# A change to a kernel

A Trainium2 kernel in raw Bass. Each change is traced through the code before it is run; then its result is given, and at the end why.

## The inputs

From the reference program:

~~~python
kernel_name = 'mk_dlrm_tower_d1_rec_r8_e1ff2c'
~~~

The reference program's inputs, by name, type and shape:

~~~text
r_bottom_mlp_out: float32 [512, 128]
ids: int32 [512, 27]
tbl_0: float32 [125000, 128]
tbl_1: float32 [12500, 128]
tbl_2: float32 [1000, 128]
tbl_3: float32 [1000, 128]
tbl_4: float32 [1250, 128]
tbl_5: float32 [1250, 128]
tbl_6: float32 [12500, 128]
tbl_7: float32 [12500, 128]
tbl_8: float32 [1250, 128]
tbl_9: float32 [12500, 128]
tbl_10: float32 [1000, 128]
tbl_11: float32 [1000, 128]
tbl_12: float32 [1000, 128]
tbl_13: float32 [12500, 128]
tbl_14: float32 [1000, 128]
tbl_15: float32 [1000, 128]
tbl_16: float32 [1250, 128]
tbl_17: float32 [1000, 128]
tbl_18: float32 [12500, 128]
tbl_19: float32 [1250, 128]
tbl_20: float32 [1000, 128]
tbl_21: float32 [1000, 128]
tbl_22: float32 [1250, 128]
tbl_23: float32 [12500, 128]
tbl_24: float32 [12500, 128]
tbl_25: float32 [1000, 128]
tbl_26: float32 [1000, 128]
W_top1: float32 [607, 512]
b_top1: float32 [512]
W_top2: float32 [512, 256]
b_top2: float32 [256]
W_top3: float32 [256, 1]
~~~

## The kernel

This version passes the check below.

~~~python
from contextlib import ExitStack
from itertools import combinations
import concourse.bass as bass
from concourse import mybir
F32 = mybir.dt.float32
F16 = mybir.dt.float16
I16 = mybir.dt.int16
F32R = mybir.dt.float32r
I32 = mybir.dt.int32
ALU = mybir.AluOpType
ACT = mybir.ActivationFunctionType
P = 128
QUAD = 32
PER_GRAM = P // QUAD
N_ONE_HOT = 9
N_LATE = 2
LATE_FROM = 2
WARM_UP = (20, 14)
TABLE_RING = 5
TABLE_K = 8
ACT_BLOCKS = (1, 2)
LOW_PARTS = 4
IN_FLIGHT = 2
ONE_HOT_ROWS = 2048
SIDE = 2
TOGETHER = 1
def pair_slots(feat):
    cols = feat - 1
    tiles = 3
    extra = cols - 2 * tiles * PER_GRAM
    short = [extra + 1 + tiles * (PER_GRAM - 1 - r) for r in range(PER_GRAM)]
    long = [cols + 1 - tiles * (PER_GRAM - r) for r in range(PER_GRAM)]
    free_row = [min(long[r] + tiles - 1, QUAD - 1 - (short[r] + tiles - 1)) for r in range(PER_GRAM)]
    free_row[-1] = QUAD - (short[-1] + tiles - 1)
    extra_row = free_row[-1] - extra
    assert extra >= 0 and cols < QUAD
    for r in range(PER_GRAM):
        assert free_row[r] >= long[r] + tiles - 1 and free_row[r] + short[r] + tiles - 1 <= QUAD - (r < PER_GRAM - 1)
    assert extra_row >= long[-1] + extra - 1
    return tiles, extra, short, long, free_row, extra_row
def plan_tables(vocab):
    least = min(vocab)
    small = [f for f in range(len(vocab)) if vocab[f] == least and least % TABLE_K == 0 and least < ONE_HOT_ROWS]
    def runs_without(one_hot):
        runs = []
        for f in range(len(vocab)):
            if f in one_hot:
                continue
            if runs and runs[-1][-1] == f - 1 and len(runs[-1]) < 4:
                runs[-1].append(f)
            else:
                runs.append([f])
        return runs
    choices = [(fs, late) for fs in combinations(small, N_ONE_HOT)
               for late in combinations([f for f in small if f not in fs], N_LATE)]
    one_hot, late = min(choices, key=lambda c: len(runs_without(c[0])) + len(runs_without(c[0] + c[1])))
    return one_hot, late, runs_without(one_hot), runs_without(one_hot + late)
def dlrm_tower_kernel(nc, bottom_t, ids, ids_t, tables, w1_ab, w1_tiles, w2, b2, w3, out):
    B, FEAT = ids.shape
    D = bottom_t.shape[0]
    N1, N2 = w2.shape
    CHUNKS = B // P
    COLS = FEAT - 1
    TILES, EXTRA, SHORT, LONG, FREE_ROW, EXTRA_ROW = pair_slots(FEAT)
    STAGE = EXTRA + TILES
    GROUPS = P // PER_GRAM
    GSTEP = QUAD * TOGETHER
    PER_BANK = 512 // GSTEP
    BANKS = 4
    GRAM_ROWS = QUAD * (TOGETHER - 1) + COLS
    K1 = N1 // P
    BANK = 512
    one_hot, late, early_runs, late_runs = plan_tables([t.shape[0] for t in tables])
    loaded = one_hot + late
    N_ALL = len(loaded)
    LATE_COL = LATE_FROM * P
    act_blocks = [ACT_BLOCKS[n % 2] * (n < N_ONE_HOT) for n in range(N_ALL)]
    ACT_HOT_BY = [sum(act_blocks[:n + 1]) for n in range(N_ALL)]
    DVE_HOT_BY = [(n + 1) * TABLE_K - ACT_HOT_BY[n] for n in range(N_ALL)]
    LAST = CHUNKS - 1
    sizes = [[16, 16]] * LAST + [[8, 8, 8, 8]]
    gram_units, banks_used = [], 0
    for c in range(CHUNKS):
        for u, n in enumerate(sizes[c]):
            gram_units.append((c, sum(sizes[c][:u]), n, banks_used % BANKS * PER_BANK))
            banks_used += -(-n // PER_BANK)
    UNITS_BY = [sum(len(sizes[b]) for b in range(c + 1)) for c in range(CHUNKS)]
    runs = [list(early_runs if c < LATE_FROM else late_runs) for c in range(CHUNKS)]
    end_run = runs[LAST].pop()
    runs[LAST] += [end_run[:-1], end_run[-1:]]
    RUNS = [len(runs[c]) for c in range(CHUNKS)]
    LATE_RUNS = [2 * (c == LAST) for c in range(CHUNKS)]
    BETWEEN = [3, 2, 0]
    AFTER_DENSE1 = UNITS_BY[LAST] - 2
    EARLY_RUNS = min(N_ONE_HOT - 1, RUNS[0])
    DVE_LATER = max(N_ONE_HOT - 4, 0)
    slot = {f: i for i, f in enumerate(f for run in runs[0] for f in run)}
    TBL_ROWS = tables[one_hot[0]].shape[0]
    TP = TBL_ROWS // TABLE_K
    TP16 = TP // 16 * 16
    pt_order = [(c, i) for c in range(CHUNKS) for i in range(RUNS[c])]
    with ExitStack() as ctx:
        def sb(name, shape, dt=F32):
            return ctx.enter_context(nc.sbuf_tensor(name, shape, dt))
        def ps(name, shape):
            return ctx.enter_context(nc.psum_tensor(name, shape, F32))
        def sem(name):
            return ctx.enter_context(nc.semaphore(name))
        ids_sb = sb("ids_sb", [P, CHUNKS * FEAT], I32)
        ids_b = sb("ids_b", [P, TABLE_RING, B], I16)
        row_i = sb("row_i", [P, TABLE_K], I32)
        row_f = sb("row_f", [P, TABLE_K])
        tbl = sb("tbl", [P, TABLE_RING, TABLE_K, D])
        high = sb("high", [P, 2, TABLE_K, D], F32R)
        low = sb("low", [P, 2, TABLE_K, D], F32R)
        hot = sb("hot", [P, 2, TABLE_K, B], F32R)
        away = sb("away", [P, B])
        rows = sb("rows", [P, 2, len(slot), D])
        ET = sb("ET", [P, CHUNKS, P // SIDE, QUAD, SIDE])
        Z = sb("Z", [P, 2, 2 * STAGE, P])
        W1Z = sb("W1Z", [P, TILES, N1])
        W1A_B = sb("W1A_B", [P, 2, N1])
        W1AB = sb("W1AB", [P, N1])
        W2S = sb("W2S", [P, K1, N2])
        W3S = sb("W3S", [P, N2])
        b2_sb = sb("b2_sb", [P, N2])
        ident = sb("ident", [P, P])
        ones = sb("ones", [1, P])
        warm = sb("warm", [P, P], F16)
        botT = sb("botT", [P, CHUNKS, P])
        H1T = sb("H1T", [P, K1, P])
        H2 = sb("H2", [P, N2])
        prod = sb("prod", [P, N2])
        y = sb("y", [P, CHUNKS])
        pT = [ps(f"pT{i}", [P, BANK]) for i in range(2)]
        pG = ps("pG", [P, BANKS * PER_BANK * GSTEP])
        pH = ps("pH", [P, K1 * P])
        pF = ps("pF", [P, N2])
        spare_use = (LAST, RUNS[LAST] - 2)
        pH_last = pT[pt_order.index(spare_use) % 2]
        ids_in = sem("ids_in")
        tbl_in = [sem(f"tbl_in_{n}") for n in range(N_ALL)]
        ids_b_in = [sem(f"ids_b_in_{n}") for n in range(N_ALL)]
        bot_in = sem("bot_in")
        w1ab_in = sem("w1ab_in")
        weights_in = sem("weights_in")
        w1z_in = sem("w1z_in")
        rows_in = [[sem(f"rows_in_{c}_{i}") for i in range(RUNS[c])] for c in range(CHUNKS)]
        ident_zero = sem("ident_zero")
        ident_done = sem("ident_done")
        row_i_done = sem("row_i_done")
        row_f_done = sem("row_f_done")
        high_done = sem("high_done")
        low_done = sem("low_done")
        hot_done = sem("hot_done")
        away_done = sem("away_done")
        hot_act_done = sem("hot_act_done")
        looked_up = sem("looked_up")
        lookup_moved = sem("lookup_moved")
        pads_done = sem("pads_done")
        w1ab_done = sem("w1ab_done")
        transposed = sem("transposed")
        et_act = sem("et_act")
        et_dve = sem("et_dve")
        grams = sem("grams")
        z_act = sem("z_act")
        z_dve = sem("z_dve")
        packed = sem("packed")
        packed_pool = sem("packed_pool")
        packed_act = sem("packed_act")
        warm_done = sem("warm_done")
        dense1 = sem("dense1")
        z_zeroed = sem("z_zeroed")
        ones_done = sem("ones_done")
        h1_done = sem("h1_done")
        dense2 = sem("dense2")
        h2_done = sem("h2_done")
        y_done = sem("y_done")
        out_done = sem("out_done")
        block = ctx.enter_context(nc.Block())
        def mover(i):
            return (et_dve, et_act)[i % 2]
        def moved_until(c, i):
            return sum(len(range(i % 2, RUNS[b], 2)) for b in range(c)) + i // 2 + 1
        def transposed_until(c, i):
            return sum(RUNS[:c]) + i + 1
        def units_of(c):
            return range(UNITS_BY[c] - len(sizes[c]), UNITS_BY[c])
        def unit_before(k):
            _, _, n, at = gram_units[k]
            return max((j for j in range(k) if gram_units[j][3] < at + n and at < gram_units[j][3] + gram_units[j][2]), default=None)
        def columns(n):
            return slice(LATE_COL if n >= N_ONE_HOT else 0, B)
        def lookup_bank(n):
            if n >= N_ONE_HOT:
                return pF[:, 0:B - LATE_COL]
            return pG[:, n % 2 * (BANKS // 2) * BANK:n % 2 * (BANKS // 2) * BANK + B]
        def pack(eng, c, r):
            n = SHORT[r] + TILES - 1
            return eng.dma_start(Z[QUAD * r + FREE_ROW[r]:QUAD * r + FREE_ROW[r] + n, c % 2, STAGE + EXTRA:2 * STAGE, :],
                                 Z[QUAD * r:QUAD * r + n, c % 2, EXTRA:STAGE, :])
        def pack_extra(eng, c):
            at = P - QUAD
            return eng.dma_start(Z[at + EXTRA_ROW:at + EXTRA_ROW + EXTRA, c % 2, STAGE + EXTRA:STAGE + 2 * EXTRA, :],
                                 Z[at:at + EXTRA, c % 2, 0:EXTRA, :])
        @block.sync
        def _(sp):
            sp.dma_start(ids_sb[:, :], ids.rearrange("(p c) f -> p (c f)", c=CHUNKS)).then_inc(ids_in, 16)
            for n, f in enumerate(loaded):
                if n >= TABLE_RING:
                    sp.wait_ge(hot_done, DVE_HOT_BY[n - TABLE_RING])
                    sp.wait_ge(away_done, ACT_HOT_BY[n - TABLE_RING])
                    sp.wait_ge(low_done, (n - TABLE_RING + 1) * LOW_PARTS)
                elif n >= IN_FLIGHT:
                    sp.wait_ge(tbl_in[n - IN_FLIGHT], 32)
                elif n:
                    sp.wait_ge(ids_b_in[n - 1], 16)
                at = columns(n)
                sp.dma_start(ids_b[:, n % TABLE_RING, at], ids_t[f:f + 1, at].to_broadcast([P, at.stop - at.start])
                             ).then_inc(ids_b_in[n], 16)
                t = tables[f].rearrange("(p k) d -> p k d", k=TABLE_K)
                sp.dma_start(tbl[0:TP16, n % TABLE_RING, :, :], t[0:TP16, :, :]).then_inc(tbl_in[n], 16)
                sp.dma_start(tbl[TP16:TP, n % TABLE_RING, :, :], t[TP16:TP, :, :]).then_inc(tbl_in[n], 16)
            sp.wait_ge(tbl_in[N_ALL - 1], 32)
            sp.dma_start(W1A_B[:, :, :], w1_ab).then_inc(w1ab_in, 16)
            sp.dma_start(botT[:, :, :], bottom_t.rearrange("d (c p) -> d c p", c=CHUNKS)).then_inc(bot_in, 16)
            sp.wait_ge(w1ab_in, 16)
            sp.dma_start(W1Z[:, :, :], w1_tiles).then_inc(w1z_in, 16)
            sp.dma_start(b2_sb[:, :], b2.rearrange("(a n) -> a n", a=1).to_broadcast([P, N2])).then_inc(weights_in, 16)
            sp.dma_start(W2S[:, :, :], w2.rearrange("(k p) n -> p k n", p=P)).then_inc(weights_in, 16)
            sp.dma_start(W3S[:, :], w3.rearrange("n a -> a n").to_broadcast([P, N2])).then_inc(weights_in, 16)
            for c in range(CHUNKS):
                sp.wait_ge(z_dve, UNITS_BY[c])
                sp.wait_ge(z_act, UNITS_BY[c])
                for r in range(PER_GRAM if c < LAST else PER_GRAM // 2):
                    pack(sp, c, r).then_inc(packed, 16)
                if c < LAST:
                    pack_extra(sp, c).then_inc(packed, 16)
            sp.wait_ge(y_done, CHUNKS)
            sp.dma_start(out.rearrange("(p c) a -> p (c a)", c=CHUNKS), y[:, :]).then_inc(out_done, 16)
            sp.wait_ge(out_done, 16)
        @block.gpsimd
        def _(pool):
            pool.wait_ge(ident_zero, 1)
            pool.affine_select(out=ident[:, :], in_=ident[:, :], compare_op=ALU.not_equal, fill=1.0,
                               base=0, pattern=[[-1, P]], channel_multiplier=1).then_inc(ident_done, 1)
            pool.iota(row_i[:, :], pattern=[[1, TABLE_K]], base=0, channel_multiplier=TABLE_K).then_inc(row_i_done, 1)
            pool.wait_ge(ids_in, 16)
            for c in range(CHUNKS):
                for i, run in enumerate(runs[c]):
                    if c >= 2:
                        pool.wait_ge(transposed, transposed_until(c - 2, max(
                            j for j, before in enumerate(runs[c - 2]) if set(before) & set(run))))
                    for f in run:
                        pool.indirect_dma_start(
                            out=rows[:, c % 2, slot[f], :], out_offset=None, in_=tables[f][:, :],
                            in_offset=bass.IndirectOffsetOnAxis(ap=ids_sb[:, c * FEAT + f:c * FEAT + f + 1], axis=0),
                        ).then_inc(rows_in[c][i], 16)
            pool.wait_ge(z_dve, UNITS_BY[LAST])
            pool.wait_ge(z_act, UNITS_BY[LAST])
            pack(pool, LAST, PER_GRAM - 1).then_inc(packed_pool, 16)
        def move_run(engine_copy, eng, c, i):
            eng.wait_ge(transposed, transposed_until(c, i))
            f0, n = runs[c][i][0], len(runs[c][i])
            engine_copy(ET[:, c, :, f0:f0 + n, :].rearrange("d q f a -> d f q a"),
                        pT[pt_order.index((c, i)) % 2][:, 0:n * P].rearrange("d (f q a) -> d f q a", q=P // SIDE, a=SIDE)
                        ).then_inc(mover(i), 1)
        def move_gram(engine_copy, eng, k, half, moved):
            c, g0, count, at_bank = gram_units[k]
            eng.wait_ge(grams, k + 1)
            if c >= 2 and g0 == 0:
                eng.wait_ge(dense1, c - 1)
            at = g0 * PER_GRAM
            for s in (2 * half, 2 * half + 1):
                for r in range(PER_GRAM):
                    n = TILES + EXTRA * (r == PER_GRAM - 1)
                    by = LONG[r] - SHORT[r]
                    at_col = at_bank * GSTEP + COLS * (s % TOGETHER) + SHORT[r] + TILES - n - 1
                    corner = pG[QUAD * s:QUAD * s + COLS, at_col:at_col + 1]
                    to = Z[QUAD * r:QUAD * r + COLS, c % 2, :, at:at + count * PER_GRAM
                           ].rearrange("m (g t) (j s a) -> m g t j s a", g=2, s=PER_GRAM, a=SIDE)
                    of = bass.AP(tensor=corner.tensor, offset=corner.offset,
                                 ap=[corner.ap[0], [by, 2], [1, n], [SIDE * GSTEP, count // SIDE], [GSTEP, SIDE]])
                    last = engine_copy(to[:, :, STAGE - n:STAGE, :, s, :], of)
            last.then_inc(moved, 1)
        @block.scalar
        def _(act):
            def make_high(n):
                act.wait_ge(tbl_in[n], 32)
                if n >= 2:
                    act.wait_ge(looked_up, n - 1)
                nc.scalar.copy(high[0:TP, n % 2, :, :], tbl[0:TP, n % TABLE_RING, :, :]).then_inc(high_done, 1)
            def one_hot_blocks(n):
                act.wait_ge(ids_b_in[n], 16)
                if n == 0:
                    act.wait_ge(row_f_done, 1)
                for k in range(TABLE_K - act_blocks[n], TABLE_K):
                    made = ACT_HOT_BY[n] - (TABLE_K - k)
                    if made:
                        act.wait_ge(hot_act_done, made)
                    nc.scalar.activation(away[0:TP, :], ids_b[0:TP, n % TABLE_RING, :], ACT.Abs, scale=-1.0,
                                         bias=row_f[0:TP, k:k + 1]).then_inc(away_done, 1)
                    act.wait_ge(away_done, made + 1)
                    if n >= 2:
                        act.wait_ge(looked_up, n - 1)
                    nc.scalar.activation(hot[0:TP, n % 2, k, :], away[0:TP, :],
                                         ACT.Relu, scale=-1.0, bias=1.0).then_inc(hot_act_done, 1)
            def move_lookup(n):
                act.wait_ge(looked_up, n + 1)
                nc.scalar.copy(ET[:, columns(n).start // P:CHUNKS, :, loaded[n], :].rearrange("d c q a -> d (c q) a"),
                               lookup_bank(n).rearrange("d (q a) -> d q a", a=SIDE)).then_inc(lookup_moved, 1)
            def zero_pads():
                nc.scalar.memzero(ET[:, :, :, FEAT:QUAD, :].rearrange("d c q f a -> d (c q) (f a)")).then_inc(pads_done, 1)
            zero_pads()
            make_high(0)
            one_hot_blocks(0)
            for n in range(N_ONE_HOT):
                if n + 1 < N_ONE_HOT:
                    make_high(n + 1)
                    one_hot_blocks(n + 1)
                if n:
                    move_lookup(n - 1)
                if n >= 2 and (n - 2) % 2 == 1 and n - 2 < EARLY_RUNS:
                    move_run(nc.scalar.copy, act, 0, n - 2)
            make_high(N_ONE_HOT)
            move_lookup(N_ONE_HOT - 1)
            def relu_h1(c):
                act.wait_ge(dense1, c + 1)
                half = K1 // 2
                for k in (0, half):
                    src = pH[:, k * P:(k + half) * P]
                    if c == LAST and k == half:
                        act.wait_ge(dense1, c + 2)
                        src = pH_last[:, 0:half * P]
                    nc.scalar.activation(H1T[:, k:k + half, :].rearrange("n k p -> n (k p)"),
                                         src, ACT.Relu).then_inc(h1_done, 1)
            def runs_of(c, first, end):
                for i in range(first, end):
                    if i % 2 == 1:
                        move_run(nc.scalar.copy, act, c, i)
            runs_of(0, max(N_ONE_HOT - 2, 0), RUNS[0])
            act.wait_ge(z_zeroed, 1)
            act.wait_ge(ones_done, 1)
            for c in range(LAST):
                first, *others = units_of(c)
                if c == 0:
                    make_high(N_ONE_HOT + 1)
                move_gram(nc.scalar.copy, act, first, 1, z_act)
                runs_of(c + 1, 0, BETWEEN[c])
                if c == 0:
                    move_lookup(N_ONE_HOT)
                if c:
                    relu_h1(c - 1)
                for k in others:
                    move_gram(nc.scalar.copy, act, k, 1, z_act)
                if c == 0:
                    move_lookup(N_ONE_HOT + 1)
                runs_of(c + 1, BETWEEN[c], RUNS[c + 1] - LATE_RUNS[c + 1])
                runs_of(c + 1, RUNS[c + 1] - LATE_RUNS[c + 1], RUNS[c + 1])
            for k in units_of(LAST):
                if k == AFTER_DENSE1:
                    relu_h1(LAST - 1)
                move_gram(nc.scalar.copy, act, k, 1, z_act)
            act.wait_ge(z_dve, UNITS_BY[LAST])
            act.wait_ge(z_act, UNITS_BY[LAST])
            pack(nc.scalar, LAST, PER_GRAM // 2).then_inc(packed_act, 16)
            pack_extra(nc.scalar, LAST).then_inc(packed_act, 16)
            relu_h1(LAST)
        @block.vector
        def _(dve):
            nc.vector.memset(ident[:, :], 0.0).then_inc(ident_zero, 1)
            nc.vector.memset(warm[:, :], 0.0).then_inc(warm_done, 1)
            nc.vector.memset(Z[:, :, :, :], 0.0).then_inc(z_zeroed, 1)
            dve.wait_ge(row_i_done, 1)
            nc.vector.tensor_copy(row_f[:, :], row_i[:, :]).then_inc(row_f_done, 1)
            dve.wait_ge(z_zeroed, 1)
            nc.vector.memset(Z[0:QUAD, :, 2 * STAGE - 1, :], 1.0).then_inc(ones_done, 1)
            nc.vector.memset(ones[:, :], 1.0).then_inc(ones_done, 1)
            dve.wait_ge(row_f_done, 1)
            def prepare(n):
                dve.wait_ge(ids_b_in[n], 16)
                if n >= 2:
                    dve.wait_ge(looked_up, n - 1)
                step = TABLE_K // LOW_PARTS
                for k in range(TABLE_K - act_blocks[n]):
                    part = k - 1
                    if 0 <= part < LOW_PARTS:
                        at = slice(part * step, (part + 1) * step)
                        dve.wait_ge(high_done, n + 1)
                        nc.vector.tensor_tensor(low[0:TP, n % 2, at, :], tbl[0:TP, n % TABLE_RING, at, :],
                                                high[0:TP, n % 2, at, :], ALU.subtract).then_inc(low_done, 1)
                    nc.vector.tensor_scalar(hot[0:TP, n % 2, k, columns(n)], ids_b[0:TP, n % TABLE_RING, columns(n)],
                                            row_f[0:TP, k:k + 1], None, ALU.is_equal).then_inc(hot_done, 1)
            for n in range(N_ONE_HOT):
                prepare(n)
                if n >= 2 and (n - 2) % 2 == 0 and n - 2 < min(EARLY_RUNS, DVE_LATER):
                    move_run(nc.vector.tensor_copy, dve, 0, n - 2)
            def dense3(c):
                dve.wait_ge(dense2, c + 1)
                if c == 0:
                    dve.wait_ge(weights_in, 3 * 16)
                if c:
                    dve.wait_ge(y_done, c)
                h2 = pF
                if c < LAST:
                    nc.vector.tensor_tensor(H2[:, :], pF[:, :], b2_sb[:, :], ALU.add).then_inc(h2_done, 1)
                    dve.wait_ge(h2_done, c + 1)
                    h2 = H2
                nc.vector.scalar_tensor_tensor(out=prod[:, :], in0=h2[:, :], scalar=0.0, in1=W3S[:, :],
                                               op0=ALU.max, op1=ALU.mult, accum_out=y[:, c:c + 1]).then_inc(y_done, 1)
            def runs_of(c, first, end):
                for i in range(first, end):
                    if i % 2 == 0:
                        move_run(nc.vector.tensor_copy, dve, c, i)
            runs_of(0, DVE_LATER, RUNS[0])
            prepare(N_ONE_HOT)
            for c in range(LAST):
                first, *others = units_of(c)
                move_gram(nc.vector.tensor_copy, dve, first, 0, z_dve)
                runs_of(c + 1, 0, BETWEEN[c])
                if c == 0:
                    prepare(N_ONE_HOT + 1)
                    dve.wait_ge(w1ab_in, 16)
                    nc.vector.tensor_tensor(W1AB[:, :], W1A_B[:, 0, :], W1A_B[:, 1, :], ALU.add).then_inc(w1ab_done, 1)
                for k in others:
                    move_gram(nc.vector.tensor_copy, dve, k, 0, z_dve)
                runs_of(c + 1, BETWEEN[c], RUNS[c + 1] - LATE_RUNS[c + 1])
                if c:
                    dense3(c - 1)
                runs_of(c + 1, RUNS[c + 1] - LATE_RUNS[c + 1], RUNS[c + 1])
            for k in units_of(LAST):
                move_gram(nc.vector.tensor_copy, dve, k, 0, z_dve)
            dense3(LAST - 1)
            dense3(LAST)
        @block.tensor
        def _(pe):
            def free_pt(use):
                k = pt_order.index(use)
                if k >= 2:
                    before = pt_order[k - 2]
                    pe.wait_ge(mover(before[1]), moved_until(*before))
                return pT[k % 2]
            def transpose_run(c, i):
                pe.wait_ge(rows_in[c][i], 16 * len(runs[c][i]))
                bank = free_pt((c, i))
                for x, f in enumerate(runs[c][i]):
                    last = nc.tensor.transpose(bank[:, x * P:(x + 1) * P], rows[:, c % 2, slot[f], :], ident[:, :])
                last.then_inc(transposed, 1)
            def dense_layer2(c):
                if c == 0:
                    pe.wait_ge(lookup_moved, N_ALL)
                if 0 < c < LAST:
                    pe.wait_ge(h2_done, c)
                for k in range(K1):
                    if k % (K1 // 2) == 0:
                        pe.wait_ge(h1_done, 2 * c + k // (K1 // 2) + 1)
                    last = nc.tensor.matmul(pF[:, :], H1T[:, k, :], W2S[:, k, :],
                                            start=k == 0 and c < LAST, stop=k == K1 - 1)
                last.then_inc(dense2, 1)
            pe.wait_ge(warm_done, 1)
            for x in range(sum(WARM_UP)):
                nc.tensor.matmul(pF[:, 0:P], warm[:, :], warm[:, :], start=True, stop=True)
            def look_up(n):
                if 2 <= n < N_ONE_HOT:
                    pe.wait_ge(lookup_moved, n - 1)
                elif n > N_ONE_HOT:
                    pe.wait_ge(lookup_moved, n)
                half = TABLE_K // 2
                first, second = range(half), range(half, TABLE_K)
                for x, (part, blocks) in enumerate(((high, first), (low, first), (high, second), (low, second))):
                    if x == 0:
                        pe.wait_ge(high_done, n + 1)
                    for k in blocks:
                        if part is high and k < TABLE_K - act_blocks[n]:
                            pe.wait_ge(hot_done, DVE_HOT_BY[n] - (TABLE_K - act_blocks[n]) + k + 1)
                        elif part is high:
                            pe.wait_ge(hot_act_done, ACT_HOT_BY[n] - (TABLE_K - k) + 1)
                        else:
                            pe.wait_ge(low_done, n * LOW_PARTS + k * LOW_PARTS // TABLE_K + 1)
                        last = nc.tensor.matmul(lookup_bank(n), part[0:TP, n % 2, k, :],
                                                hot[0:TP, n % 2, k, columns(n)],
                                                start=x == 0 and k == 0, stop=x == 3 and k == TABLE_K - 1)
                last.then_inc(looked_up, 1)
            for n in range(N_ONE_HOT):
                look_up(n)
                if 0 < n <= EARLY_RUNS:
                    if n == 1:
                        pe.wait_ge(ident_done, 1)
                    transpose_run(0, n - 1)
            for i in range(EARLY_RUNS, RUNS[0]):
                transpose_run(0, i)
            def dense_layer1(c, weights, acts, units=range(K1), first=False, last=False):
                for k in units:
                    bank, at, clears = pH, k, k == 0
                    if c == LAST and k >= K1 // 2:
                        bank, at, clears = pH_last, k - K1 // 2, k == K1 // 2
                    done = nc.tensor.matmul(bank[:, at * P:(at + 1) * P], weights[:, k * P:(k + 1) * P], acts,
                                            start=first and clears, stop=last, skip_group_check=True)
                return done
            def dense_layer1_bottom(c, units=range(K1)):
                if c:
                    pe.wait_ge(h1_done, 2 * c)
                else:
                    pe.wait_ge(bot_in, 16)
                    pe.wait_ge(w1ab_done, 1)
                if c == LAST and K1 - 1 in units:
                    pe.wait_ge(mover(spare_use[1]), moved_until(*spare_use))
                dense_layer1(c, W1AB, botT[:, c, :], units, first=True)
            def gram_unit(k):
                c, g0, count, at_bank = gram_units[k]
                if unit_before(k) is not None:
                    pe.wait_ge(z_dve, unit_before(k) + 1)
                    pe.wait_ge(z_act, unit_before(k) + 1)
                for j in range(count):
                    q0 = (g0 + j) // SIDE * PER_GRAM
                    four = ET[:, c, q0:q0 + PER_GRAM, :, (g0 + j) % SIDE]
                    at = (at_bank + j) * GSTEP
                    for s in range(0, PER_GRAM, TOGETHER):
                        some = four[:, s:s + TOGETHER]
                        last = nc.tensor.matmul(pG[QUAD * s:QUAD * s + GRAM_ROWS, at:at + TOGETHER * COLS],
                                                some.rearrange("d s f -> d (s f)")[:, 0:GRAM_ROWS], some[:, :, 1:FEAT],
                                                start=True, stop=True, tile_position=(0, QUAD * s))
                last.then_inc(grams, 1)
            def pair_tile(c, t, units=range(K1)):
                return dense_layer1(c, W1Z[:, t, :], Z[:, c % 2, STAGE + EXTRA + t, :], units, last=t == TILES - 1)
            def wait_packed(c):
                if c < LAST:
                    pe.wait_ge(packed, 16 * (PER_GRAM + 1) * (c + 1))
                else:
                    pe.wait_ge(packed, 16 * ((PER_GRAM + 1) * LAST + PER_GRAM // 2))
                    pe.wait_ge(packed_act, 2 * 16)
                    pe.wait_ge(packed_pool, 16)
            pe.wait_ge(pads_done, 1)
            pe.wait_ge(lookup_moved, N_ONE_HOT)
            for c in range(LAST):
                for i in range(max(RUNS[c] - 2, 0), RUNS[c]):
                    pe.wait_ge(mover(i), moved_until(c, i))
                waiting = list(range(RUNS[c + 1] - LATE_RUNS[c + 1]))
                def next_run(until):
                    if waiting and waiting[0] < until:
                        transpose_run(c + 1, waiting.pop(0))
                first, *others = units_of(c)
                gram_unit(first)
                next_run(BETWEEN[c])
                if c == 0:
                    look_up(N_ONE_HOT)
                if c > 1:
                    dense_layer1_bottom(c - 1)
                if c:
                    wait_packed(c - 1)
                    for t in range(TILES):
                        next_run(BETWEEN[c])
                        done = pair_tile(c - 1, t)
                    done.then_inc(dense1, 1)
                else:
                    pe.wait_ge(weights_in, 3 * 16)
                    pe.wait_ge(ones_done, 1)
                    pe.wait_ge(w1z_in, 16)
                while waiting and waiting[0] < BETWEEN[c]:
                    next_run(BETWEEN[c])
                for k in others:
                    gram_unit(k)
                next_run(len(RUNS) * P)
                if c == 0:
                    dense_layer1_bottom(c)
                    look_up(N_ONE_HOT + 1)
                next_run(len(RUNS) * P)
                if c:
                    dense_layer2(c - 1)
                if c + 1 == LAST:
                    dense_layer1_bottom(c)
                while waiting:
                    next_run(len(RUNS) * P)
                for i in range(RUNS[c + 1] - LATE_RUNS[c + 1], RUNS[c + 1]):
                    transpose_run(c + 1, i)
            for i in range(RUNS[LAST] - 2, RUNS[LAST]):
                pe.wait_ge(mover(i), moved_until(LAST, i))
            for k in units_of(LAST):
                if k == AFTER_DENSE1:
                    wait_packed(LAST - 1)
                    for t in range(TILES):
                        done = pair_tile(LAST - 1, t)
                    done.then_inc(dense1, 1)
                gram_unit(k)
            dense_layer2(LAST - 1)
            dense_layer1_bottom(LAST)
            pe.wait_ge(ones_done, 2)
            pe.wait_ge(h2_done, LAST)
            nc.tensor.matmul(pF[:, :], ones[0:1, :], b2_sb[0:1, :], start=True, stop=False)
            wait_packed(LAST)
            for units in (range(K1 // 2), range(K1 // 2, K1)):
                for t in range(TILES):
                    done = pair_tile(LAST, t, units)
                done.then_inc(dense1, 1)
            dense_layer2(LAST)
def kernel(**inputs):
    import numpy as np
    import concourse.bacc as bacc
    from concourse.bass_utils import run_bass_kernel_spmd
    n_tables = sum(name.startswith("tbl_") for name in inputs)
    tables = [np.ascontiguousarray(inputs[f"tbl_{i}"]) for i in range(n_tables)]
    bottom = np.asarray(inputs["r_bottom_mlp_out"])
    ids = np.ascontiguousarray(inputs["ids"])
    w1 = np.asarray(inputs["W_top1"])
    w2 = np.ascontiguousarray(inputs["W_top2"])
    n_ids, feat = ids.shape
    d, n1 = bottom.shape[1], w1.shape[1]
    chunks = n_ids // P
    pair_rows = feat * (feat - 1) // 2
    tiles, extra, short, long, free_row, extra_row = pair_slots(feat)
    w1_tiles = np.zeros((P, tiles, n1), w1.dtype)
    def put(f, row, t):
        at = d + f * (f - 1) // 2
        w1_tiles[row:row + f, t] = w1[at:at + f]
    for r in range(PER_GRAM):
        for t in range(tiles):
            put(long[r] + t, QUAD * r, t)
            put(short[r] + t, QUAD * r + free_row[r], t)
    for t in range(extra):
        put(t + 1, P - QUAD + extra_row, t)
    w1_tiles[QUAD - 1, tiles - 1] = np.asarray(inputs["b_top1"])
    w1_ab = np.ascontiguousarray(np.stack([w1[0:d], w1[d + pair_rows:d + pair_rows + d]], axis=1))
    def by_chunk(a):
        return np.ascontiguousarray(a.reshape(P, chunks, -1).transpose(2, 1, 0).reshape(-1, n_ids))
    nc = bacc.Bacc("TRN2", target_bir_lowering=False, num_devices=1)
    arrays = {}
    def given(name, a):
        arrays[f"in_{name}"] = a
        return nc.dram_tensor(f"in_{name}", a.shape, mybir.dt.from_np(a.dtype), kind="ExternalInput").ap()
    out = nc.dram_tensor("out_y", (n_ids, 1), F32, kind="ExternalOutput").ap()
    dlrm_tower_kernel(nc, given("bottom_t", by_chunk(bottom)), given("ids", ids), given("ids_t", by_chunk(ids).view(np.int16)[:, ::2].copy()),
                      [given(f"tbl_{i}", t) for i, t in enumerate(tables)],
                      given("w1_ab", w1_ab), given("w1_tiles", w1_tiles), given("W_top2", w2),
                      given("b_top2", np.ascontiguousarray(inputs["b_top2"])),
                      given("W_top3", np.ascontiguousarray(inputs["W_top3"])), out)
    r = run_bass_kernel_spmd(nc, [arrays], core_ids=[0])
    return r.results[0]["out_y"]
~~~

## The check

Each version is built for the chip and then run in the instruction-level simulator with its race detector on. The run must end, and the outputs must be finite and agree with the reference within bounds. A version can fail by a data race, a semaphore race, a deadlock, NaN or inf, wrong values, a read of memory that it has not written, or a refusal by the build. The simulator fills memory that was never written with NaN and refuses most reads of bytes that still belong to an earlier tile. The race detector takes semaphore waits and drains, with what follows from them, as order. Queue order serves between TensorE's matmuls and transposes, except in the row-tile case below; on another engine it does not order a compute instruction's write after an earlier compute instruction's read, whatever the distance. It also counts as data races, when nothing orders them, two engines on one PSUM bank and 32-partition quadrant, reads included; two matmuls from different row tiles of one tiling mode into one bank and quadrant; and two Pool instructions in which different Q7 cores both read or both write the same 16 partitions, the cores being counted from each operand's start partition. A wait on an engine's compute instruction covers its earlier compute instructions. Most reads of SBUF or PSUM bytes last written under another tensor's name are refused, padding included.

## Change 1, to the kernel above

~~~diff
--- before.py
+++ after.py
@@ -12,10 +12,10 @@
 P = 128
 QUAD = 32
 PER_GRAM = P // QUAD
-N_ONE_HOT = 9
+N_ONE_HOT = 10
 N_LATE = 2
 LATE_FROM = 2
-WARM_UP = (20, 14)
+WARM_UP = 72
 TABLE_RING = 5
 TABLE_K = 8
 ACT_BLOCKS = (1, 2)
@@ -89,9 +89,6 @@
     end_run = runs[LAST].pop()
     runs[LAST] += [end_run[:-1], end_run[-1:]]
     RUNS = [len(runs[c]) for c in range(CHUNKS)]
-    LATE_RUNS = [2 * (c == LAST) for c in range(CHUNKS)]
-    BETWEEN = [3, 2, 0]
-    AFTER_DENSE1 = UNITS_BY[LAST] - 2
     EARLY_RUNS = min(N_ONE_HOT - 1, RUNS[0])
     DVE_LATER = max(N_ONE_HOT - 4, 0)
     slot = {f: i for i, f in enumerate(f for run in runs[0] for f in run)}
@@ -141,6 +138,7 @@
         ids_in = sem("ids_in")
         tbl_in = [sem(f"tbl_in_{n}") for n in range(N_ALL)]
         ids_b_in = [sem(f"ids_b_in_{n}") for n in range(N_ALL)]
+        tbl_half_in = sem("tbl_half_in")
         bot_in = sem("bot_in")
         w1ab_in = sem("w1ab_in")
         weights_in = sem("weights_in")
@@ -165,7 +163,7 @@
         grams = sem("grams")
         z_act = sem("z_act")
         z_dve = sem("z_dve")
-        packed = sem("packed")
+        packed = [sem(f"packed_{c}") for c in range(CHUNKS)]
         packed_pool = sem("packed_pool")
         packed_act = sem("packed_act")
         warm_done = sem("warm_done")
@@ -189,6 +187,8 @@
         def unit_before(k):
             _, _, n, at = gram_units[k]
             return max((j for j in range(k) if gram_units[j][3] < at + n and at < gram_units[j][3] + gram_units[j][2]), default=None)
+        def pieces(n):
+            return 1 + (n == 0)
         def columns(n):
             return slice(LATE_COL if n >= N_ONE_HOT else 0, B)
         def lookup_bank(n):
@@ -213,18 +213,17 @@
                     sp.wait_ge(low_done, (n - TABLE_RING + 1) * LOW_PARTS)
                 elif n >= IN_FLIGHT:
                     sp.wait_ge(tbl_in[n - IN_FLIGHT], 32)
-                elif n:
-                    sp.wait_ge(ids_b_in[n - 1], 16)
                 at = columns(n)
                 sp.dma_start(ids_b[:, n % TABLE_RING, at], ids_t[f:f + 1, at].to_broadcast([P, at.stop - at.start])
                              ).then_inc(ids_b_in[n], 16)
                 t = tables[f].rearrange("(p k) d -> p k d", k=TABLE_K)
-                sp.dma_start(tbl[0:TP16, n % TABLE_RING, :, :], t[0:TP16, :, :]).then_inc(tbl_in[n], 16)
-                sp.dma_start(tbl[TP16:TP, n % TABLE_RING, :, :], t[TP16:TP, :, :]).then_inc(tbl_in[n], 16)
-            sp.wait_ge(tbl_in[N_ALL - 1], 32)
+                for x in range(pieces(n)):
+                    ks = slice(x * TABLE_K // pieces(n), (x + 1) * TABLE_K // pieces(n))
+                    landed = tbl_half_in if x + 1 < pieces(n) else tbl_in[n]
+                    sp.dma_start(tbl[0:TP16, n % TABLE_RING, ks, :], t[0:TP16, ks, :]).then_inc(landed, 16)
+                    sp.dma_start(tbl[TP16:TP, n % TABLE_RING, ks, :], t[TP16:TP, ks, :]).then_inc(landed, 16)
             sp.dma_start(W1A_B[:, :, :], w1_ab).then_inc(w1ab_in, 16)
             sp.dma_start(botT[:, :, :], bottom_t.rearrange("d (c p) -> d c p", c=CHUNKS)).then_inc(bot_in, 16)
-            sp.wait_ge(w1ab_in, 16)
             sp.dma_start(W1Z[:, :, :], w1_tiles).then_inc(w1z_in, 16)
             sp.dma_start(b2_sb[:, :], b2.rearrange("(a n) -> a n", a=1).to_broadcast([P, N2])).then_inc(weights_in, 16)
             sp.dma_start(W2S[:, :, :], w2.rearrange("(k p) n -> p k n", p=P)).then_inc(weights_in, 16)
@@ -233,9 +232,9 @@
                 sp.wait_ge(z_dve, UNITS_BY[c])
                 sp.wait_ge(z_act, UNITS_BY[c])
                 for r in range(PER_GRAM if c < LAST else PER_GRAM // 2):
-                    pack(sp, c, r).then_inc(packed, 16)
+                    pack(sp, c, r).then_inc(packed[c], 16)
                 if c < LAST:
-                    pack_extra(sp, c).then_inc(packed, 16)
+                    pack_extra(sp, c).then_inc(packed[c], 16)
             sp.wait_ge(y_done, CHUNKS)
             sp.dma_start(out.rearrange("(p c) a -> p (c a)", c=CHUNKS), y[:, :]).then_inc(out_done, 16)
             sp.wait_ge(out_done, 16)
@@ -286,10 +285,12 @@
         @block.scalar
         def _(act):
             def make_high(n):
-                act.wait_ge(tbl_in[n], 32)
                 if n >= 2:
                     act.wait_ge(looked_up, n - 1)
-                nc.scalar.copy(high[0:TP, n % 2, :, :], tbl[0:TP, n % TABLE_RING, :, :]).then_inc(high_done, 1)
+                for x in range(pieces(n)):
+                    ks = slice(x * TABLE_K // pieces(n), (x + 1) * TABLE_K // pieces(n))
+                    act.wait_ge(tbl_half_in if x + 1 < pieces(n) else tbl_in[n], 32)
+                    nc.scalar.copy(high[0:TP, n % 2, ks, :], tbl[0:TP, n % TABLE_RING, ks, :]).then_inc(high_done, 1)
             def one_hot_blocks(n):
                 act.wait_ge(ids_b_in[n], 16)
                 if n == 0:
@@ -317,9 +318,10 @@
             for n in range(N_ONE_HOT):
                 if n + 1 < N_ONE_HOT:
                     make_high(n + 1)
-                    one_hot_blocks(n + 1)
                 if n:
                     move_lookup(n - 1)
+                if n + 1 < N_ONE_HOT:
+                    one_hot_blocks(n + 1)
                 if n >= 2 and (n - 2) % 2 == 1 and n - 2 < EARLY_RUNS:
                     move_run(nc.scalar.copy, act, 0, n - 2)
             make_high(N_ONE_HOT)
@@ -341,25 +343,20 @@
             runs_of(0, max(N_ONE_HOT - 2, 0), RUNS[0])
             act.wait_ge(z_zeroed, 1)
             act.wait_ge(ones_done, 1)
+            make_high(N_ONE_HOT + 1)
             for c in range(LAST):
-                first, *others = units_of(c)
-                if c == 0:
-                    make_high(N_ONE_HOT + 1)
-                move_gram(nc.scalar.copy, act, first, 1, z_act)
-                runs_of(c + 1, 0, BETWEEN[c])
+                for k in units_of(c):
+                    move_gram(nc.scalar.copy, act, k, 1, z_act)
+                runs_of(c + 1, 0, 2)
                 if c == 0:
                     move_lookup(N_ONE_HOT)
-                if c:
+                    move_lookup(N_ONE_HOT + 1)
+                else:
                     relu_h1(c - 1)
-                for k in others:
-                    move_gram(nc.scalar.copy, act, k, 1, z_act)
-                if c == 0:
-                    move_lookup(N_ONE_HOT + 1)
-                runs_of(c + 1, BETWEEN[c], RUNS[c + 1] - LATE_RUNS[c + 1])
-                runs_of(c + 1, RUNS[c + 1] - LATE_RUNS[c + 1], RUNS[c + 1])
+                if c + 1 == LAST:
+                    relu_h1(c)
+                runs_of(c + 1, 2, RUNS[c + 1])
             for k in units_of(LAST):
-                if k == AFTER_DENSE1:
-                    relu_h1(LAST - 1)
                 move_gram(nc.scalar.copy, act, k, 1, z_act)
             act.wait_ge(z_dve, UNITS_BY[LAST])
             act.wait_ge(z_act, UNITS_BY[LAST])
@@ -383,14 +380,12 @@
                     dve.wait_ge(looked_up, n - 1)
                 step = TABLE_K // LOW_PARTS
                 for k in range(TABLE_K - act_blocks[n]):
-                    part = k - 1
-                    if 0 <= part < LOW_PARTS:
-                        at = slice(part * step, (part + 1) * step)
-                        dve.wait_ge(high_done, n + 1)
-                        nc.vector.tensor_tensor(low[0:TP, n % 2, at, :], tbl[0:TP, n % TABLE_RING, at, :],
-                                                high[0:TP, n % 2, at, :], ALU.subtract).then_inc(low_done, 1)
                     nc.vector.tensor_scalar(hot[0:TP, n % 2, k, columns(n)], ids_b[0:TP, n % TABLE_RING, columns(n)],
                                             row_f[0:TP, k:k + 1], None, ALU.is_equal).then_inc(hot_done, 1)
+                for at in (slice(k, k + step) for k in range(0, TABLE_K, step)):
+                    dve.wait_ge(high_done, n + 1 + (n > 0 or at.stop > TABLE_K // 2))
+                    nc.vector.tensor_tensor(low[0:TP, n % 2, at, :], tbl[0:TP, n % TABLE_RING, at, :],
+                                            high[0:TP, n % 2, at, :], ALU.subtract).then_inc(low_done, 1)
             for n in range(N_ONE_HOT):
                 prepare(n)
                 if n >= 2 and (n - 2) % 2 == 0 and n - 2 < min(EARLY_RUNS, DVE_LATER):
@@ -414,23 +409,22 @@
                         move_run(nc.vector.tensor_copy, dve, c, i)
             runs_of(0, DVE_LATER, RUNS[0])
             prepare(N_ONE_HOT)
+            prepare(N_ONE_HOT + 1)
             for c in range(LAST):
-                first, *others = units_of(c)
-                move_gram(nc.vector.tensor_copy, dve, first, 0, z_dve)
-                runs_of(c + 1, 0, BETWEEN[c])
+                for k in units_of(c):
+                    move_gram(nc.vector.tensor_copy, dve, k, 0, z_dve)
+                runs_of(c + 1, 0, 2)
                 if c == 0:
-                    prepare(N_ONE_HOT + 1)
                     dve.wait_ge(w1ab_in, 16)
                     nc.vector.tensor_tensor(W1AB[:, :], W1A_B[:, 0, :], W1A_B[:, 1, :], ALU.add).then_inc(w1ab_done, 1)
-                for k in others:
-                    move_gram(nc.vector.tensor_copy, dve, k, 0, z_dve)
-                runs_of(c + 1, BETWEEN[c], RUNS[c + 1] - LATE_RUNS[c + 1])
+                runs_of(c + 1, 2, 4)
                 if c:
                     dense3(c - 1)
-                runs_of(c + 1, RUNS[c + 1] - LATE_RUNS[c + 1], RUNS[c + 1])
+                if c + 1 == LAST:
+                    dense3(c)
+                runs_of(c + 1, 4, RUNS[c + 1])
             for k in units_of(LAST):
                 move_gram(nc.vector.tensor_copy, dve, k, 0, z_dve)
-            dense3(LAST - 1)
             dense3(LAST)
         @block.tensor
         def _(pe):
@@ -449,6 +443,7 @@
             def dense_layer2(c):
                 if c == 0:
                     pe.wait_ge(lookup_moved, N_ALL)
+                    pe.wait_ge(weights_in, 3 * 16)
                 if 0 < c < LAST:
                     pe.wait_ge(h2_done, c)
                 for k in range(K1):
@@ -458,19 +453,17 @@
                                             start=k == 0 and c < LAST, stop=k == K1 - 1)
                 last.then_inc(dense2, 1)
             pe.wait_ge(warm_done, 1)
-            for x in range(sum(WARM_UP)):
+            for x in range(WARM_UP):
                 nc.tensor.matmul(pF[:, 0:P], warm[:, :], warm[:, :], start=True, stop=True)
             def look_up(n):
                 if 2 <= n < N_ONE_HOT:
                     pe.wait_ge(lookup_moved, n - 1)
                 elif n > N_ONE_HOT:
                     pe.wait_ge(lookup_moved, n)
-                half = TABLE_K // 2
-                first, second = range(half), range(half, TABLE_K)
-                for x, (part, blocks) in enumerate(((high, first), (low, first), (high, second), (low, second))):
-                    if x == 0:
-                        pe.wait_ge(high_done, n + 1)
-                    for k in blocks:
+                for part in (high, low):
+                    for k in range(TABLE_K):
+                        if part is high and k % (TABLE_K // 2) == 0:
+                            pe.wait_ge(high_done, n + 1 + (n > 0 or k > 0))
                         if part is high and k < TABLE_K - act_blocks[n]:
                             pe.wait_ge(hot_done, DVE_HOT_BY[n] - (TABLE_K - act_blocks[n]) + k + 1)
                         elif part is high:
@@ -479,7 +472,7 @@
                             pe.wait_ge(low_done, n * LOW_PARTS + k * LOW_PARTS // TABLE_K + 1)
                         last = nc.tensor.matmul(lookup_bank(n), part[0:TP, n % 2, k, :],
                                                 hot[0:TP, n % 2, k, columns(n)],
-                                                start=x == 0 and k == 0, stop=x == 3 and k == TABLE_K - 1)
+                                                start=part is high and k == 0, stop=part is low and k == TABLE_K - 1)
                 last.then_inc(looked_up, 1)
             for n in range(N_ONE_HOT):
                 look_up(n)
@@ -525,64 +518,57 @@
                 return dense_layer1(c, W1Z[:, t, :], Z[:, c % 2, STAGE + EXTRA + t, :], units, last=t == TILES - 1)
             def wait_packed(c):
                 if c < LAST:
-                    pe.wait_ge(packed, 16 * (PER_GRAM + 1) * (c + 1))
+                    pe.wait_ge(packed[c], 16 * (PER_GRAM + 1))
                 else:
-                    pe.wait_ge(packed, 16 * ((PER_GRAM + 1) * LAST + PER_GRAM // 2))
+                    pe.wait_ge(packed[c], 16 * (PER_GRAM // 2))
                     pe.wait_ge(packed_act, 2 * 16)
                     pe.wait_ge(packed_pool, 16)
+            def dense_layer1_pairs(c):
+                wait_packed(c)
+                if c == 0:
+                    pe.wait_ge(ones_done, 1)
+                    pe.wait_ge(w1z_in, 16)
+                for t in range(TILES):
+                    done = pair_tile(c, t)
+                done.then_inc(dense1, 1)
             pe.wait_ge(pads_done, 1)
             pe.wait_ge(lookup_moved, N_ONE_HOT)
             for c in range(LAST):
                 for i in range(max(RUNS[c] - 2, 0), RUNS[c]):
                     pe.wait_ge(mover(i), moved_until(c, i))
-                waiting = list(range(RUNS[c + 1] - LATE_RUNS[c + 1]))
-                def next_run(until):
-                    if waiting and waiting[0] < until:
-                        transpose_run(c + 1, waiting.pop(0))
-                first, *others = units_of(c)
-                gram_unit(first)
-                next_run(BETWEEN[c])
+                waiting = list(range(RUNS[c + 1]))
+                def next_run():
+                    transpose_run(c + 1, waiting.pop(0))
+                for k in units_of(c):
+                    gram_unit(k)
+                next_run()
+                next_run()
                 if c == 0:
                     look_up(N_ONE_HOT)
-                if c > 1:
-                    dense_layer1_bottom(c - 1)
-                if c:
-                    wait_packed(c - 1)
-                    for t in range(TILES):
-                        next_run(BETWEEN[c])
-                        done = pair_tile(c - 1, t)
-                    done.then_inc(dense1, 1)
+                    next_run()
+                    look_up(N_ONE_HOT + 1)
+                    next_run()
+                    dense_layer1_bottom(c)
                 else:
-                    pe.wait_ge(weights_in, 3 * 16)
-                    pe.wait_ge(ones_done, 1)
-                    pe.wait_ge(w1z_in, 16)
-                while waiting and waiting[0] < BETWEEN[c]:
-                    next_run(BETWEEN[c])
-                for k in others:
-                    gram_unit(k)
-                next_run(len(RUNS) * P)
-                if c == 0:
+                    dense_layer1_pairs(c - 1)
+                    next_run()
+                    dense_layer2(c - 1)
+                if c + 1 < LAST:
+                    while len(waiting):
+                        next_run()
+                    if c:
+                        dense_layer1_bottom(c)
+                else:
                     dense_layer1_bottom(c)
-                    look_up(N_ONE_HOT + 1)
-                next_run(len(RUNS) * P)
-                if c:
-                    dense_layer2(c - 1)
-                if c + 1 == LAST:
-                    dense_layer1_bottom(c)
-                while waiting:
-                    next_run(len(RUNS) * P)
-                for i in range(RUNS[c + 1] - LATE_RUNS[c + 1], RUNS[c + 1]):
-                    transpose_run(c + 1, i)
+                    dense_layer1_pairs(c)
+                    next_run()
+                    dense_layer2(c)
+                    while len(waiting):
+                        next_run()
             for i in range(RUNS[LAST] - 2, RUNS[LAST]):
                 pe.wait_ge(mover(i), moved_until(LAST, i))
             for k in units_of(LAST):
-                if k == AFTER_DENSE1:
-                    wait_packed(LAST - 1)
-                    for t in range(TILES):
-                        done = pair_tile(LAST - 1, t)
-                    done.then_inc(dense1, 1)
                 gram_unit(k)
-            dense_layer2(LAST - 1)
             dense_layer1_bottom(LAST)
             pe.wait_ge(ones_done, 2)
             pe.wait_ge(h2_done, LAST)
~~~

### Trace

1. Hunks in order.
 - Constants: `N_ONE_HOT` 9→10; `WARM_UP` becomes the int 72.
 - `LATE_RUNS`, `BETWEEN` and `AFTER_DENSE1` are removed.
 - New semaphore `tbl_half_in`; `packed` becomes one semaphore per chunk; new helper `pieces(n)`.
 - SP: waits on `ids_b_in[n-1]`, `tbl_in[N_ALL-1]` and `w1ab_in` go; table 0 loads in two halves of `TABLE_K`.
 - ACT: `make_high` copies by halves for n=0; `move_lookup(n-1)` moves ahead of `one_hot_blocks(n+1)`; `make_high(N_ONE_HOT+1)` and the chunk loop are reordered.
 - DVE: hot blocks first, then all of `low`; both late `prepare` calls precede the grams; `dense3(LAST-1)` moves into the loop.
 - PE: `weights_in` wait moves into `dense_layer2(0)`; lookup order is high then low; the chunk loop is rewritten with `dense_layer1_pairs`.

2. Sizes. The old `BETWEEN` had three entries, so CHUNKS=4, LAST=3, B=512. N_ALL=12. Gram units 0..9 start in pG banks 0,1,2,3,0,1,2,3,0,1. The exact runs are not worked out here. `COLS` is at least 24, so at least 25 features exist. Without 10 one-hot tables at least 15 remain, hence RUNS[1]≥4. Without 12 at least 13 remain, hence RUNS[2]≥4 and RUNS[3]≥5. Can `waiting.pop(0)` meet an empty list? Chunk 1 pops at most 4 unconditionally, chunk 2 pops 3, chunk 3 pops 4: no. Whether 12 small tables exist, and whether `end_run` has at least two members, is not worked out here.

3. `sum(WARM_UP)` on an int would raise. The hunk changes it to `range(WARM_UP)`. No other use of it or of the removed names remains in the changed text.

4. Table 0 halves. SP issues two DMAs on `tbl_half_in` (32 is the full total) and two on `tbl_in[0]` (32). ACT waits 32 on each, so no partial DMA count is trusted. `high_done` becomes 1, 2 for n=0, then n+2 for n>0. The PE waits `n + 1 + (n > 0 or k > 0)`: 1 at k=0, 2 at k=4, 3 for n=1, 13 for n=11. DVE slices 0:2 and 2:4 wait 1; 4:6 and 6:8 wait 2. All match.

5. Ring reuse. At n=5 SP waits `low_done` 4, reached only after `high_done` 2, so both high copies of table 0 have finished. `hot_done` and `away_done` cover the ids reads. The removed SP waits guarded no buffer: W1A_B, botT and W1Z are each written once, and their readers wait `w1ab_in`, `bot_in` and `w1z_in`.

6. `prepare`. Hot and low slot n%2 is written after `looked_up >= n-1`, which covers lookup n-2. For n=11, `looked_up` 10 means lookup 9 is complete. Does the late `low` wait for something behind it? `high_done` 13 needs ACT's `make_high(11)`, which follows `move_lookup(9)`, chunk 0 odd runs and `ones_done`; none needs DVE's `prepare(11)`. It closes.

7. Lookup. High k=0 has start=True and low k=7 has stop=True; no other group touches that bank between. High terms wait on each hot block, so low terms find it ready. `low_done` waits are n*4+1..n*4+4, matching four slices.

8. ACT early loop at n=1: `make_high(2)` waits `looked_up` 1, `move_lookup(0)` waits 1, then `one_hot_blocks(2)`. PE `look_up(2)` waits `lookup_moved` 1, given by the move just made. At n=8: `make_high(9)`, `move_lookup(7)`, blocks 9; `look_up(9)` needs 8 moves. No cycle.
 Chunk 0 runs: DVE moves 0,2,4 at n=2,4,6, then from `DVE_LATER`=6. ACT moves 1,3,5 at n=3,5,7. No index is missed or repeated. Run i is transposed after lookup i+1, before its mover needs it.

9. PE c=0: grams 0,1; runs (1,0),(1,1); lookup 10; (1,2); lookup 11; (1,3); bottom(0). Run (1,2) needs (1,0) moved, DVE's first act after grams. Lookup 11 needs `lookup_moved` 11: ACT moves grams, (1,1), then lookup 10. Run (1,3) needs (1,1), already moved. `w1ab_done` follows (1,0) on DVE. ACT's `move_lookup(11)` waits 12, which PE gives before (1,3). The later runs alternate through both movers. Late lookups use pF, whose prior writer is PE warm-up.

10. PE c=1: grams 2,3, (2,0),(2,1), pairs(0). Chunk 0 is packed after z counts 2; `packed[0]` totals 80 and the wait is 16*5. Then (2,2), layer2(0) with `lookup_moved` 12 and `weights_in` 48 before the first W2S read and pF overwrite. ACT has (2,1), then `relu_h1(0)` on `dense1` 1. DVE has (2,0),(2,2), then `dense3(0)` on `dense2` 1. After this PE issues (2,3) onward; bottom(1) waits `h1_done` 2, closing the pH overwrite.

11. PE c=2: grams 4,5 wait z counts 1 and 2 for banks 0,1. Late ET columns are visible through the earlier `lookup_moved` 12. Then (3,0),(3,1), pairs(1), (3,2), layer2(1) with `h2_done` 1, bottom(2) with `h1_done` 4, pairs(2), (3,3), layer2(2), the rest. Could pairs(2) wait on a gram mover stuck behind a dense step? ACT and DVE move 4 and 5 first, after `dense1` 1, which exists. ACT runs (3,1), relu(1), relu(2), then (3,3). DVE runs (3,0),(3,2), dense3(1), dense3(2), then (3,4). PE needs only (3,1) for (3,3), and (3,2) for (3,4). (3,5) needs (3,3), which ACT reaches after `dense1` 3. `dense_layer2(2)` needs `h2_done` 2, from dense3(1). No cycle.

12. H1T reuse: `relu_h1(1)` waits `dense1` 2; pairs(1) comes after layer2(0) on PE. `relu_h1(2)` waits 3, after layer2(1). `relu_h1(3)` comes after layer2(2). The check's rule that a wait on an engine's compute instruction covers its earlier compute instructions closes these.

13. Tail: chunk 3 grams wait z of units 2,3,4,5. bottom(3) waits `h1_done` 6 and the spare mover before using pH_last; both final pT movers were waited. The b2 matmul waits `h2_done` 3, given by dense3(2) in the loop. `wait_packed(3)`: packed[3]=32, packed_act=32, packed_pool=16, matching the two, two and one DMAs. `dense1` reaches 4 and 5 for `relu_h1(3)`.

14. PSUM sharing: relu reads pH while PE writes pF or pT; gram readers and late lookup writers use different banks. Z slot reuse waits `dense1` c-1, which follows the packed DMAs. `rows` shrinks with `slot`; semaphores grow by a handful.

15. Nothing fails on the printed lines. The riskiest new access is look_up(11) into pF followed by layer2(0); `lookup_moved` n=11 and `N_ALL` close it. What is left is the vocabulary's effect on run shapes, which is not worked out here. Forecast: it should pass.

Verdict before the run: it passes the check (chance of passing: 86 in 100).

### Result

The version passed the check. It also gave the right result on a Trainium2 chip.

## Why change 1 passed

A near version failed with a semaphore race:

~~~text
SemaphoreRace: SP (I-130) increments semaphore 176:packed from 80 to 96 and is not ordered after PE (I-1828)'s wait for it >= 80, which can be met by SP (I-123) (incremented it to 16), SP (I-124) (incremented it to 32), SP (I-125) (incremented it to 48), SP (I-126) (incremented it to 64), SP (I-127) (incremented it to 80) and also by SP (I-124) (incremented it to 32), SP (I-125) (incremented it to 48), SP (I-126) (incremented it to 64), SP (I-127) (incremented it to 80) and this update: on hardware the wait may pass after either.
~~~

From that version to this one:

~~~diff
--- before.py
+++ after.py
@@ -90,5 +90,4 @@
     runs[LAST] += [end_run[:-1], end_run[-1:]]
     RUNS = [len(runs[c]) for c in range(CHUNKS)]
-    LATE_RUNS = [2 * (c == LAST) for c in range(CHUNKS)]
     EARLY_RUNS = min(N_ONE_HOT - 1, RUNS[0])
     DVE_LATER = max(N_ONE_HOT - 4, 0)
@@ -165,5 +164,5 @@
         z_act = sem("z_act")
         z_dve = sem("z_dve")
-        packed = sem("packed")
+        packed = [sem(f"packed_{c}") for c in range(CHUNKS)]
         packed_pool = sem("packed_pool")
         packed_act = sem("packed_act")
@@ -234,7 +233,7 @@
                 sp.wait_ge(z_act, UNITS_BY[c])
                 for r in range(PER_GRAM if c < LAST else PER_GRAM // 2):
-                    pack(sp, c, r).then_inc(packed, 16)
+                    pack(sp, c, r).then_inc(packed[c], 16)
                 if c < LAST:
-                    pack_extra(sp, c).then_inc(packed, 16)
+                    pack_extra(sp, c).then_inc(packed[c], 16)
             sp.wait_ge(y_done, CHUNKS)
             sp.dma_start(out.rearrange("(p c) a -> p (c a)", c=CHUNKS), y[:, :]).then_inc(out_done, 16)
@@ -520,7 +519,7 @@
             def wait_packed(c):
                 if c < LAST:
-                    pe.wait_ge(packed, 16 * (PER_GRAM + 1) * (c + 1))
+                    pe.wait_ge(packed[c], 16 * (PER_GRAM + 1))
                 else:
-                    pe.wait_ge(packed, 16 * ((PER_GRAM + 1) * LAST + PER_GRAM // 2))
+                    pe.wait_ge(packed[c], 16 * (PER_GRAM // 2))
                     pe.wait_ge(packed_act, 2 * 16)
                     pe.wait_ge(packed_pool, 16)
~~~

The easiest place to break is the pack wait. PE now issues both gram units of chunk 1 before `dense_layer1_pairs(0)` waits. Their movers can bring `z_dve` and `z_act` to 4, so SP may start packing chunk 1 while chunk 0's five pack DMAs are unfinished and PE still waits for 80.

In the near version all chunks share `packed`. The message shows SP I-130 raising it from 80 to 96, likely chunk 1's first pack. It also shows that 80 can be met by I-124 to I-127 plus that update, without I-123. PE could then read Z rows that I-123 had not filled.

Here `pack(sp, c, r).then_inc(packed[c], 16)` and `pe.wait_ge(packed[c], 16 * (PER_GRAM + 1))` give each chunk its own semaphore. Its total on SP is exactly 80, so the wait needs all five. Chunk 3 needs 32, its own total.

The first kernel shared `packed` safely: its PE waited for the previous chunk's packs after `gram_unit(first)` and before the other gram unit, or in chunk 3 before the last two of its four units, so the next chunk's z count could not complete earlier.

The deciding rule, that an increment which a wait does not count must be ordered after the wait or after the increments that it counts, fits the message. The Trainium skill's DMA page agrees: DMAs in flight on one semaphore can fill each other's count.

The trace in hindsight. The forecast was right. Step 10 came closest: "`packed[0]` totals 80 and the wait is 16*5". It checked the sum but did not ask whether chunk 1's packs could be in flight then, the risk that the near run shows. Step 15 named `look_up(11)` as riskiest instead.

Step 9 is false in "Late lookups use pF, whose prior writer is PE warm-up": that holds for lookup 10; for lookup 11 the prior writer is lookup 10, and its `lookup_moved` wait of 11 closes it.

Steps 2 and 15 did not work out the vocabulary's effect on the run shapes. The pass settles that enough small tables exist and that the run lists suffice for these inputs. The separate chip run gave the right result.

To carry over. When a reordering lets a later chunk's DMAs start before an earlier chunk's wait has passed, check that they do not increment the semaphore which that wait reads, unless they are ordered after the increments which that wait counts; a correct cumulative total is not enough.
